# Graph attention layer followed by eight-head self-attention with layer normalisation

A Trainium2 kernel in raw Bass, and a series of changes to it. Each change is traced through the code, then its result is given.

The kernel takes 128 graphs in 32 groups of four, and `over_groups` runs a software pipeline in which iteration `t` computes the graph-attention layer and the Q and K projections of group `t + 1` (`front`) beside the multi-head attention and layer norm of group `t` (`attn`). The sync queue loads and stores, TensorE does all matrix products and transposes, ScalarE the exponentials and most PSUM copies, VectorE the reductions and normalisation, and GpSimd the adjacency products and the inverse deviation. The eight PSUM banks are two each for scores, transposed probabilities and `f_ps`, plus `ot_ps` and `y_ps`. The `f_ps` banks are reused in the order of `FRONT0` and `FRONT1`, counted by `f_filled` and `f_drained`. The other working buffers are ordered by these counts and by semaphores that count groups, or slices with `n = G * t + s`.

## The inputs

The reference program's inputs, by name, type and shape:

~~~text
x: float32 [128, 128, 256]
adj: float32 [128, 128, 128]
L0_gnn_fc_w: float32 [256, 256]
L0_gnn_fc_b: float32 [256]
L0_gnn_q_w: float32 [1, 256]
L0_gnn_q_b: float32 [1]
L0_gnn_k_w: float32 [1, 256]
L0_gnn_k_b: float32 [1]
L1_gnn_Wq: float32 [256, 256]
L1_gnn_bq: float32 [256]
L1_gnn_Wk: float32 [256, 256]
L1_gnn_bk: float32 [256]
L1_gnn_Wv: float32 [256, 256]
L1_gnn_bv: float32 [256]
L1_gnn_Wo: float32 [256, 256]
L1_gnn_bo: float32 [256]
L1_gnn_gamma: float32 [256]
L1_gnn_beta: float32 [256]
~~~

## The kernel

This version passes the check below.

~~~python
from contextlib import ExitStack
import concourse.bass as bass
from concourse import mybir
B, N, D = 128, 128, 256
H = 8
DK = D // H
P = 128
C = D // P
HC = H // C
G = 4
T = B // G
NEG = -1.0e9
SLOPE = 0.01
CLIP = 1e-8
EPS = 1e-5
SCALE = float(DK) ** -0.5
F32 = mybir.dt.float32
ALU = mybir.AluOpType
ACT = mybir.ActivationFunctionType
AX_X = mybir.AxisListType.X
FRONT0 = ["V01", "fp1", "fp3", "V23", "AV01", "x1T01", "Q0", "K0"]
FRONT1 = ["fp0", "fp2", "kb", "ET", "AV23", "x1T23", "Q1", "K1"]
NEXT0 = [n for n in FRONT0 if n[0] != "V"]
OWN0 = [n for n in FRONT0 if n[0] == "V"]
def gat_then_attention(nc, x, xT, adj, fc_w, fc_wT, fc_b, q_w, q_b, k_w, k_b,
                       WqT, bq, WkT, bk, WvT, bv, WoT, bo, gamma, beta, out):
    with ExitStack() as ctx:
        def sb(name, *shape):
            return ctx.enter_context(nc.sbuf_tensor(name, [P, *shape], F32))
        def bank(name):
            return ctx.enter_context(nc.psum_tensor(name, [P, 512], F32))
        def sem(name):
            return ctx.enter_context(nc.semaphore(name))
        ident = sb("ident", P)
        ones = sb("ones", P)
        halves = sb("halves", 1)
        fcw_nat = sb("fcw_nat", C, D)
        fcw = sb("fcw", C, D + 2)
        qk_w = sb("qk_w", C, 2)
        fcb_col = sb("fcb_col", C)
        qkb = sb("qkb", 2)
        fcb = sb("fcb", D + 2)
        wq, wk, wv, wo = (sb(n, C, D) for n in ("wq", "wk", "wv", "wo"))
        bq_col, bk_col, bv_col = (sb(n, C) for n in ("bq_col", "bk_col", "bv_col"))
        bq_scaled = sb("bq_scaled", C)
        bo_row, gamma_row, beta_row = (sb(n, D) for n in ("bo_row", "gamma_row", "beta_row"))
        x_in = sb("x_in", G, D)
        xT_in = sb("xT_in", G, C, N)
        adj_in = sb("adj_in", G, N)
        mask = sb("mask", G, N)
        fp = sb("fp", G, D + 2)
        logit = sb("logit", G, N)
        leaky = sb("leaky", G, N)
        neg_max0 = sb("neg_max0", G)
        neg_leaky_max = sb("neg_leaky_max", G)
        exp0 = sb("exp0", G, N)
        sum0 = sb("sum0", G)
        rinv0 = sb("rinv0", G)
        exp0T = sb("exp0T", G, N)
        x1 = sb("x1", G, D)
        x1T = sb("x1T", G, C, N)
        resid = sb("resid", G, D)
        adj_clip = sb("adj_clip", G, N)
        QT = sb("QT", C, G, N)
        KT = sb("KT", C, G, HC, N)
        V = sb("V", G, D)
        neg_max = sb("neg_max", H)
        probs = sb("probs", 2, H, N)
        sums = sb("sums", H)
        rinv = sb("rinv", H)
        probsT = sb("probsT", H, N)
        OT = sb("OT", C, N)
        y = sb("y", D)
        stats = sb("stats", 6)
        mean_var = sb("mean_var", 2)
        var_eps = sb("var_eps", 1)
        rstd = sb("rstd", 1)
        centred = sb("centred", D)
        out_sb = sb("out_sb", G, D)
        s_ps = [bank("s_ps0"), bank("s_ps1")]
        pt_ps = [bank("pt_ps0"), bank("pt_ps1")]
        f_ps = [bank("f_ps0"), bank("f_ps1")]
        ot_ps = bank("ot_ps")
        y_ps = bank("y_ps")
        weights_loaded = sem("weights_loaded")
        ident_step = sem("ident_step")
        consts_ready = sem("consts_ready")
        kt_zeroed = sem("kt_zeroed")
        fold_filled = sem("fold_filled")
        fold_copied = sem("fold_copied")
        bias_step = sem("bias_step")
        bq_ready = sem("bq_ready")
        x_loaded, xT_loaded, adj_loaded = sem("x_loaded"), sem("xT_loaded"), sem("adj_loaded")
        f_filled = [sem("f_filled0"), sem("f_filled1")]
        f_drained = [sem("f_drained0"), sem("f_drained1")]
        mask_ready = sem("mask_ready")
        leaky_ready = sem("leaky_ready")
        max0_ready = sem("max0_ready")
        neg_leaky_ready = sem("neg_leaky_ready")
        exp0_ready = sem("exp0_ready")
        rinv0_ready = sem("rinv0_ready")
        resid_ready = sem("resid_ready")
        clip_ready = sem("clip_ready")
        s_filled = [sem("s_filled0"), sem("s_filled1")]
        max_ready = [sem("max_ready0"), sem("max_ready1")]
        exp_ready = [sem("exp_ready0"), sem("exp_ready1")]
        masked_ready = [sem("masked_ready0"), sem("masked_ready1")]
        sum_ready = [sem("sum_ready0"), sem("sum_ready1")]
        rinv_ready = [sem("rinv_ready0"), sem("rinv_ready1")]
        probs_ready = [sem("probs_ready0"), sem("probs_ready1")]
        pt_filled = [sem("pt_filled0"), sem("pt_filled1")]
        pt_copied = [sem("pt_copied0"), sem("pt_copied1")]
        ot_filled, ot_copied = sem("ot_filled"), sem("ot_copied")
        y_filled, y_ready = sem("y_filled"), sem("y_ready")
        stats_ready, var_ready = sem("stats_ready"), sem("var_ready")
        eps_added, rstd_ready = sem("eps_added"), sem("rstd_ready")
        centred_ready, out_ready = sem("centred_ready"), sem("out_ready")
        out_stored = [sem(f"out_stored{s}") for s in range(G)]
        x_g = x.rearrange("(t g) n d -> t n g d", g=G)
        xT_g = xT.rearrange("(t g) (c p) n -> t p g c n", g=G, p=P)
        adj_g = adj.rearrange("(t g) n m -> t n g m", g=G)
        out_g = out.rearrange("(t g) n d -> t g n d", g=G)
        def at_least(eng, semaphore, value):
            if not (isinstance(value, int) and value <= 0):
                eng.wait_ge(semaphore, value)
        def wait_apart(eng, semaphore, value):
            eng.wait_ge(weights_loaded, 16 * len(WEIGHTS))
            eng.wait_ge(semaphore, value)
        def use0(name, t, front, attn):
            order = FRONT0 if front and attn else NEXT0 if front else OWN0
            return (0 if isinstance(t, int) and t < 0 else len(NEXT0) + len(FRONT0) * t) + order.index(name)
        def use1(name, t):
            return len(FRONT1) * (t + 1) + FRONT1.index(name)
        def over_groups(eng, iteration):
            iteration(-1, True, False)
            iteration(0, True, True)
            with eng.Fori(1, T - 1) as t:
                iteration(t, True, True)
            iteration(T - 1, False, True)
        WEIGHTS = [
            (fcw_nat[:, :, :], fc_w.rearrange("(c p) n -> p c n", p=P)),
            (fcw[:, :, 0:D], fc_wT.rearrange("(c p) n -> p c n", p=P)),
            (wq[:, :, :], WqT.rearrange("(c p) n -> p c n", p=P)),
            (wk[:, :, :], WkT.rearrange("(c p) n -> p c n", p=P)),
            (wv[:, :, :], WvT.rearrange("(c p) n -> p c n", p=P)),
            (wo[:, :, :], WoT.rearrange("(c p) n -> p c n", p=P)),
            (qk_w[:, :, 0], q_w.rearrange("a (c p) -> p (a c)", p=P)),
            (qk_w[:, :, 1], k_w.rearrange("a (c p) -> p (a c)", p=P)),
            (fcb_col[:, :], fc_b.rearrange("(c p) -> p c", p=P)),
            (bq_col[:, :], bq.rearrange("(c p) -> p c", p=P)),
            (bk_col[:, :], bk.rearrange("(c p) -> p c", p=P)),
            (bv_col[:, :], bv.rearrange("(c p) -> p c", p=P)),
            (fcb[:, 0:D], fc_b.partition_broadcast(P)),
            (bo_row[:, :], bo.partition_broadcast(P)),
            (gamma_row[:, :], gamma.partition_broadcast(P)),
            (beta_row[:, :], beta.partition_broadcast(P)),
            (qkb[:, 0:1], q_b.partition_broadcast(P)),
            (qkb[:, 1:2], k_b.partition_broadcast(P)),
        ]
        block = ctx.enter_context(nc.Block())
        @block.sync
        def _(sp):
            for dst, src in WEIGHTS:
                sp.dma_start(dst, src, allow_slow_non_contiguous=True).then_inc(weights_loaded, 16)
            def load_xT(u):
                if isinstance(u, int) and u == 1:
                    sp.wait_ge(f_filled[0], NEXT0.index("fp3") + 1)
                elif not isinstance(u, int) or u > 1:
                    sp.wait_ge(f_filled[0], use0("fp3", u - 2, True, True) + 1)
                sp.dma_start(xT_in[:, :, :, :], xT_g[u]).then_inc(xT_loaded, 16)
            def load_x(u):
                if not (isinstance(u, int) and u == 0):
                    sp.wait_ge(f_drained[1], use1("AV23", u - 2) + 1)
                sp.dma_start(x_in[:, :, :], x_g[u]).then_inc(x_loaded, 16)
            def load_adj(u):
                at_least(sp, clip_ready, u)
                sp.dma_start(adj_in[:, :, :], adj_g[u]).then_inc(adj_loaded, 16)
            def store(t, s):
                sp.wait_ge(out_ready, G * t + s + 1)
                sp.dma_start(out_g[t, s], out_sb[:, s, :]).then_inc(out_stored[s], 16)
            def iteration(t, load, attn):
                if load:
                    load_xT(t + 2)
                if attn:
                    store(t, 0)
                if load:
                    load_x(t + 2)
                if attn:
                    store(t, 1)
                    store(t, 2)
                if load:
                    load_adj(t + 2)
                if attn:
                    store(t, 3)
            load_xT(0)
            load_x(0)
            load_adj(0)
            iteration(-1, True, False)
            iteration(0, True, True)
            with sp.Fori(1, T - 2) as t:
                iteration(t, True, True)
            iteration(T - 2, False, True)
            iteration(T - 1, False, True)
            for s in range(G):
                sp.wait_ge(out_stored[s], 16 * T)
        @block.tensor
        def _(pe):
            mm, tr = nc.tensor.matmul, nc.tensor.transpose
            pe.wait_ge(weights_loaded, 16 * len(WEIGHTS))
            pe.wait_ge(consts_ready, 1)
            for c in range(C):
                for o in range(C):
                    mm(y_ps[:, 2 * c:2 * c + 2], fcw_nat[:, o, c * P:(c + 1) * P], qk_w[:, o, :],
                       start=(o == 0), stop=(o == C - 1))
            for o in range(C):
                last = mm(y_ps[:, 4:6], fcb_col[:, o:o + 1].to_broadcast([P, P]), qk_w[:, o, :],
                          start=(o == 0), stop=(o == C - 1))
            last.then_inc(fold_filled, 1)
            pe.wait_ge(fold_copied, 2)
            def iteration(t, front, attn):
                u = t + 1
                def fill0(name):
                    n = use0(name, t, front, attn)
                    at_least(pe, f_drained[0], n)
                    return n
                def fill1(name):
                    n = use1(name, t)
                    at_least(pe, f_drained[1], n)
                    return n
                def projected(g):
                    b = 1 - g % 2
                    (fill1 if b else fill0)(f"fp{g}")
                    for c in range(C):
                        last = mm(f_ps[b][:, 0:D + 2], xT_in[:, g, c, :], fcw[:, c, :],
                                  start=(c == 0), stop=(c == C - 1))
                    last.then_inc(f_filled[b], 1)
                def values(name, g0):
                    fill0(name)
                    for g in (g0, g0 + 1):
                        for c in range(C):
                            last = mm(f_ps[0][:, (g - g0) * D:(g - g0 + 1) * D], x1T[:, g, c, :], wv[:, c, :],
                                      start=(c == 0), stop=(c == C - 1))
                    last.then_inc(f_filled[0], 1)
                def scores(s):
                    n = G * t + s
                    for h2 in range(C):
                        at_least(pe, exp_ready[h2], n)
                        mm(s_ps[h2][:, :], QT[:, h2, s, :], KT[:, h2, s, :, :],
                           start=True, stop=True).then_inc(s_filled[h2], 1)
                def transpose_probs(s):
                    n = G * t + s
                    for h2 in range(C):
                        at_least(pe, pt_copied[h2], n)
                        pe.wait_ge(probs_ready[h2], n + 1)
                        for h in range(HC):
                            last = tr(pt_ps[h2][:, h * N:(h + 1) * N], probs[:, s % 2, h2 * HC + h, :], ident[:, :])
                        last.then_inc(pt_filled[h2], 1)
                def attend(s):
                    n = G * t + s
                    at_least(pe, ot_copied, n)
                    if s == 0:
                        pe.wait_ge(f_drained[0], use0("V01", t, front, attn) + 1)
                    if s == 2:
                        pe.wait_ge(f_drained[0], use0("V23", t, front, attn) + 1)
                    for h2 in range(C):
                        pe.wait_ge(pt_copied[h2], n + 1)
                        for h in range(HC):
                            f0 = (h2 * HC + h) * DK
                            last = mm(ot_ps[h * DK:(h + 1) * DK, h2 * N:(h2 + 1) * N], V[:, s, f0:f0 + DK],
                                      probsT[:, h2 * HC + h, :], start=True, stop=True)
                    last.then_inc(ot_filled, 1)
                def project_out(s):
                    n = G * t + s
                    at_least(pe, y_ready, n)
                    pe.wait_ge(ot_copied, n + 1)
                    for c in range(C):
                        last = mm(y_ps[:, 0:D], OT[:, c, :], wo[:, c, :], start=(c == 0), stop=(c == C - 1))
                    last.then_inc(y_filled, 1)
                def aggregate(g0):
                    b = g0 // 2
                    (fill1 if b else fill0)("AV23" if b else "AV01")
                    for g in (g0, g0 + 1):
                        last = mm(f_ps[b][:, (g - g0) * D:(g - g0 + 1) * D], exp0T[:, g, :], fp[:, g, 0:D],
                                  start=True, stop=True)
                    last.then_inc(f_filled[b], 1)
                def transpose_x1(g0):
                    b = g0 // 2
                    (fill1 if b else fill0)("x1T23" if b else "x1T01")
                    for g in (g0, g0 + 1):
                        for c in range(C):
                            last = tr(f_ps[b][:, ((g - g0) * C + c) * N:((g - g0) * C + c + 1) * N],
                                      x1[:, g, c * P:(c + 1) * P], ident[:, :])
                    last.then_inc(f_filled[b], 1)
                def project(name, w, o):
                    (fill1 if o else fill0)(name)
                    for c in range(C):
                        last = mm(f_ps[o][:, :], w[:, c, o * P:(o + 1) * P], x1T[:, :, c, :],
                                  start=(c == 0), stop=(c == C - 1))
                    last.then_inc(f_filled[o], 1)
                if attn:
                    pe.wait_ge(f_drained[0], (len(NEXT0) + len(FRONT0) * t))
                    pe.wait_ge(f_drained[1], len(FRONT1) * (t + 1))
                    scores(0)
                    values("V01", 0)
                if front:
                    pe.wait_ge(xT_loaded, 16 * (u + 1))
                    for g in range(G):
                        projected(g)
                if attn:
                    scores(1)
                    transpose_probs(0)
                if front:
                    fill1("kb")
                    pe.wait_ge(f_drained[0], use0("fp3", t, front, attn) + 1)
                    for g in range(G):
                        last = mm(f_ps[1][:, g * N:(g + 1) * N], fp[:, g, D + 1:D + 2].to_broadcast([P, P]),
                                  ident[:, :], start=True, stop=True)
                    last.then_inc(f_filled[1], 1)
                if attn:
                    values("V23", 2)
                    attend(0)
                    project_out(0)
                    scores(2)
                    transpose_probs(1)
                if front:
                    fill1("ET")
                    for g in range(G):
                        pe.wait_ge(exp0_ready, G * u + g + 1)
                        last = tr(f_ps[1][:, g * N:(g + 1) * N], exp0[:, g, :], ident[:, :])
                    last.then_inc(f_filled[1], 1)
                    pe.wait_ge(f_drained[1], use1("ET", t) + 1)
                    aggregate(0)
                if attn:
                    attend(1)
                if front:
                    aggregate(2)
                if attn:
                    project_out(1)
                if front:
                    transpose_x1(0)
                    transpose_x1(2)
                if attn:
                    scores(3)
                    transpose_probs(2)
                if front:
                    pe.wait_ge(f_drained[0], use0("x1T01", t, front, attn) + 1)
                    pe.wait_ge(f_drained[1], use1("x1T23", t) + 1)
                    project("Q0", wq, 0)
                if attn:
                    attend(2)
                if front:
                    project("Q1", wq, 1)
                if attn:
                    project_out(2)
                if front:
                    project("K0", wk, 0)
                if attn:
                    transpose_probs(3)
                if front:
                    project("K1", wk, 1)
                if attn:
                    attend(3)
                    project_out(3)
            over_groups(pe, iteration)
        @block.scalar
        def _(act):
            fn = nc.scalar.activation
            def iteration(t, front, attn):
                u = t + 1
                def exp_half(s, h2):
                    act.wait_ge(max_ready[h2], G * t + s + 1)
                    for h in range(HC):
                        last = fn(probs[:, s % 2, h2 * HC + h, :], s_ps[h2][:, h * N:(h + 1) * N], ACT.Exp,
                                  bias=neg_max[:, h2 * HC + h:h2 * HC + h + 1])
                    last.then_inc(exp_ready[h2], 1)
                def copy_pt(s):
                    act.wait_ge(pt_filled[0], G * t + s + 1)
                    fn(probsT[:, 0:HC, :], pt_ps[0][:, :], ACT.Copy).then_inc(pt_copied[0], 1)
                def copy_ot(s):
                    act.wait_ge(ot_filled, G * t + s + 1)
                    for c in range(C):
                        last = fn(OT[:, c, :], ot_ps[:, c * N:(c + 1) * N], ACT.Identity, bias=bv_col[:, c:c + 1])
                    last.then_inc(ot_copied, 1)
                def copy_v(name, g0):
                    act.wait_ge(f_filled[0], use0(name, t, front, attn) + 1)
                    fn(V[:, g0:g0 + 2, :], f_ps[0][:, :], ACT.Copy).then_inc(f_drained[0], 1)
                def copy_q(o):
                    act.wait_ge(f_filled[o], (use1("Q1", t) if o else use0("Q0", t, front, attn)) + 1)
                    fn(QT[:, o, :, :], f_ps[o][:, :], ACT.Identity, bias=bq_scaled[:, o:o + 1],
                       scale=SCALE).then_inc(f_drained[o], 1)
                def copy_k(o):
                    act.wait_ge(f_filled[o], (use1("K1", t) if o else use0("K0", t, front, attn)) + 1)
                    for h in range(HC):
                        q = slice(h * DK, (h + 1) * DK)
                        last = fn(KT[q, o, :, h, :], f_ps[o][q, :], ACT.Identity, bias=bk_col[q, o:o + 1])
                    last.then_inc(f_drained[o], 1)
                if attn:
                    exp_half(0, 0)
                    exp_half(0, 1)
                    copy_v("V01", 0)
                    exp_half(1, 0)
                    copy_pt(0)
                    exp_half(1, 1)
                    copy_v("V23", 2)
                    copy_ot(0)
                if front:
                    act.wait_ge(leaky_ready, u + 1)
                    act.wait_ge(neg_leaky_ready, u + 1)
                    for g in range(G):
                        fn(exp0[:, g, :], leaky[:, g, :], ACT.Exp, bias=neg_leaky_max[:, g:g + 1],
                           accum_out=sum0[:, g:g + 1]).then_inc(exp0_ready, 1)
                if attn:
                    exp_half(2, 0)
                    copy_pt(1)
                    exp_half(2, 1)
                if front:
                    act.wait_ge(f_filled[1], use1("ET", t) + 1)
                    fn(exp0T[:, :, :], f_ps[1][:, :], ACT.Copy).then_inc(f_drained[1], 1)
                if attn:
                    copy_ot(1)
                if front:
                    act.wait_ge(f_filled[0], use0("x1T01", t, front, attn) + 1)
                    fn(x1T[:, 0:2, :, :], f_ps[0][:, :], ACT.Copy).then_inc(f_drained[0], 1)
                    act.wait_ge(f_filled[1], use1("x1T23", t) + 1)
                    fn(x1T[:, 2:4, :, :], f_ps[1][:, :], ACT.Copy).then_inc(f_drained[1], 1)
                if attn:
                    exp_half(3, 0)
                    copy_pt(2)
                    exp_half(3, 1)
                if front:
                    copy_q(0)
                if attn:
                    copy_ot(2)
                if front:
                    copy_q(1)
                    copy_k(0)
                if attn:
                    copy_pt(3)
                if front:
                    copy_k(1)
                if attn:
                    copy_ot(3)
            act.wait_ge(weights_loaded, 16 * len(WEIGHTS))
            fn(bq_scaled[:, :], bq_col[:, :], ACT.Copy, scale=SCALE).then_inc(bq_ready, 1)
            act.wait_ge(bq_ready, 1)
            act.wait_ge(kt_zeroed, 1)
            over_groups(act, iteration)
        @block.vector
        def _(dve):
            v = nc.vector
            def iteration(t, front, attn):
                u = t + 1
                def row_max(s):
                    for h2 in range(C):
                        dve.wait_ge(s_filled[h2], G * t + s + 1)
                        v.tensor_reduce(neg_max[:, h2 * HC:(h2 + 1) * HC],
                                        s_ps[h2][:, :].rearrange("p (h n) -> p h n", h=HC), AX_X, ALU.max,
                                        negate=True).then_inc(max_ready[h2], 1)
                def row_sum(s, h2):
                    n = G * t + s
                    hs = slice(h2 * HC, (h2 + 1) * HC)
                    dve.wait_ge(masked_ready[h2], n + 1)
                    v.tensor_reduce(sums[:, hs], probs[:, s % 2, hs, :], AX_X, ALU.add).then_inc(sum_ready[h2], 1)
                    dve.wait_ge(sum_ready[h2], n + 1)
                    v.reciprocal(rinv[:, hs], sums[:, hs]).then_inc(rinv_ready[h2], 1)
                def copy_pt(s):
                    dve.wait_ge(pt_filled[1], G * t + s + 1)
                    v.tensor_copy(probsT[:, HC:H, :],
                                  pt_ps[1][:, :].rearrange("p (h n) -> p h n", h=HC)).then_inc(pt_copied[1], 1)
                def project_drain(g):
                    b = 1 - g % 2
                    name = f"fp{g}"
                    dve.wait_ge(f_filled[b], (use1(name, t) if b else use0(name, t, front, attn)) + 1)
                    v.tensor_tensor(fp[:, g, :], f_ps[b][:, 0:D + 2], fcb[:, :], ALU.add).then_inc(f_drained[b], 1)
                def add_residual(s):
                    n = G * t + s
                    dve.wait_ge(y_filled, n + 1)
                    if s == 0:
                        dve.wait_ge(resid_ready, t + 1)
                    v.tensor_tensor(y[:, :], y_ps[:, 0:D], resid[:, s, :], ALU.add).then_inc(y_ready, 1)
                    dve.wait_ge(y_ready, n + 1)
                    v.bn_stats(stats[:, :], y[:, :]).then_inc(stats_ready, 1)
                    wait_apart(dve, stats_ready, n + 1)
                    at_least(dve, rstd_ready, n)
                    v.bn_aggr(mean_var[:, :], stats[:, :]).then_inc(var_ready, 1)
                def normalise(s):
                    n = G * t + s
                    dve.wait_ge(var_ready, n + 1)
                    v.scalar_tensor_tensor(centred[:, :], y[:, :], mean_var[:, 0:1], gamma_row[:, :],
                                           ALU.subtract, ALU.mult).then_inc(centred_ready, 1)
                    dve.wait_ge(centred_ready, n + 1)
                    dve.wait_ge(rstd_ready, n + 1)
                    at_least(dve, out_stored[s], 16 * t)
                    v.scalar_tensor_tensor(out_sb[:, s, :], centred[:, :], rstd[:, 0:1], beta_row[:, :],
                                           ALU.mult, ALU.add).then_inc(out_ready, 1)
                def first_layer(g0):
                    b = g0 // 2
                    dve.wait_ge(f_filled[b], (use1("AV23", t) if b else use0("AV01", t, front, attn)) + 1)
                    if g0 == 0:
                        dve.wait_ge(rinv0_ready, u + 1)
                        at_least(dve, resid_ready, u)
                        dve.wait_ge(x_loaded, 16 * (u + 1))
                    for g in (g0, g0 + 1):
                        last = v.scalar_tensor_tensor(x1[:, g, :], f_ps[b][:, (g - g0) * D:(g - g0 + 1) * D],
                                                      rinv0[:, g:g + 1], x_in[:, g, :], ALU.mult, ALU.add)
                    last.then_inc(f_drained[b], 1)
                if attn:
                    row_max(0)
                    row_sum(0, 0)
                if front:
                    project_drain(0)
                if attn:
                    row_sum(0, 1)
                if front:
                    for g in range(1, G):
                        project_drain(g)
                if attn:
                    row_max(1)
                    copy_pt(0)
                    row_sum(1, 0)
                if front:
                    dve.wait_ge(f_filled[1], use1("kb", t) + 1)
                    dve.wait_ge(mask_ready, u + 1)
                    dve.wait_ge(f_drained[0], use0("fp3", t, front, attn) + 1)
                    dve.wait_ge(f_drained[1], use1("fp2", t) + 1)
                    for g in range(G):
                        last = v.scalar_tensor_tensor(logit[:, g, :], f_ps[1][:, g * N:(g + 1) * N],
                                                      fp[:, g, D:D + 1], mask[:, g, :], ALU.add, ALU.add)
                    last.then_inc(f_drained[1], 1)
                    dve.wait_ge(f_drained[1], use1("kb", t) + 1)
                    v.tensor_reduce(neg_max0[:, :], logit[:, :, :], AX_X, ALU.max, negate=True).then_inc(max0_ready, 1)
                    v.scalar_tensor_tensor(leaky[:, :, :], logit[:, :, :], SLOPE, logit[:, :, :],
                                           ALU.mult, ALU.max).then_inc(leaky_ready, 1)
                    dve.wait_ge(max0_ready, u + 1)
                    v.scalar_tensor_tensor(neg_leaky_max[:, :], neg_max0[:, :], SLOPE, neg_max0[:, :],
                                           ALU.mult, ALU.min).then_inc(neg_leaky_ready, 1)
                if attn:
                    row_sum(1, 1)
                    add_residual(0)
                    normalise(0)
                    row_max(2)
                    copy_pt(1)
                    row_sum(2, 0)
                if front:
                    dve.wait_ge(exp0_ready, G * (u + 1))
                    v.reciprocal(rinv0[:, :], sum0[:, :]).then_inc(rinv0_ready, 1)
                    first_layer(0)
                if attn:
                    row_sum(2, 1)
                if front:
                    first_layer(2)
                if attn:
                    add_residual(1)
                    normalise(1)
                    row_max(3)
                    copy_pt(2)
                    row_sum(3, 0)
                    row_sum(3, 1)
                    add_residual(2)
                    normalise(2)
                    copy_pt(3)
                    add_residual(3)
                    normalise(3)
            v.memset(KT[:, :, :, :, :], 0.0).then_inc(kt_zeroed, 1)
            dve.wait_ge(weights_loaded, 16 * len(WEIGHTS))
            dve.wait_ge(fold_filled, 1)
            v.tensor_copy(fcw[:, :, D:D + 2],
                          y_ps[:, 0:4].rearrange("p (c w) -> p c w", c=C)).then_inc(fold_copied, 1)
            v.tensor_tensor(fcb[:, D:D + 2], y_ps[:, 4:6], qkb[:, :], ALU.add).then_inc(fold_copied, 1)
            dve.wait_ge(fold_copied, 2)
            over_groups(dve, iteration)
        @block.gpsimd
        def _(pool):
            g_ = nc.gpsimd
            def iteration(t, front, attn):
                u = t + 1
                def mask_probs(s):
                    for h2 in range(C):
                        hs = slice(h2 * HC, (h2 + 1) * HC)
                        pool.wait_ge(exp_ready[h2], G * t + s + 1)
                        g_.tensor_tensor(probs[:, s % 2, hs, :], probs[:, s % 2, hs, :],
                                         adj_clip[:, s:s + 1, :].to_broadcast([P, HC, N]),
                                         ALU.mult).then_inc(masked_ready[h2], 1)
                def scale_probs(s):
                    for h2 in range(C):
                        hs = slice(h2 * HC, (h2 + 1) * HC)
                        pool.wait_ge(rinv_ready[h2], G * t + s + 1)
                        g_.tensor_tensor(probs[:, s % 2, hs, :], probs[:, s % 2, hs, :],
                                         rinv[:, hs].unsqueeze(2).to_broadcast([P, HC, N]),
                                         ALU.mult).then_inc(probs_ready[h2], 1)
                def inverse_deviation(s):
                    n = G * t + s
                    wait_apart(pool, var_ready, n + 1)
                    g_.tensor_scalar(var_eps[:, :], mean_var[:, 1:2], EPS, None, ALU.add).then_inc(eps_added, 1)
                    pool.wait_ge(eps_added, n + 1)
                    at_least(pool, out_ready, n)
                    g_.tensor_tensor(rstd[:, :], var_eps[:, :], halves[:, :], ALU.pow).then_inc(rstd_ready, 1)
                if attn:
                    pool.wait_ge(clip_ready, t + 1)
                    mask_probs(0)
                    scale_probs(0)
                if front:
                    pool.wait_ge(adj_loaded, 16 * (u + 1))
                    if not (isinstance(u, int) and u == 0):
                        pool.wait_ge(f_drained[1], use1("kb", t - 1) + 1)
                if attn:
                    g_.tensor_tensor(resid[:, :, :], x1[:, :, :],
                                     bo_row[:, :].unsqueeze(1).to_broadcast([P, G, D]),
                                     ALU.add).then_inc(resid_ready, 1)
                if front:
                    g_.tensor_scalar(mask[:, :, :], adj_in[:, :, :], 1.0, -NEG, ALU.subtract,
                                     ALU.mult).then_inc(mask_ready, 1)
                if attn:
                    mask_probs(1)
                    scale_probs(1)
                    inverse_deviation(0)
                    mask_probs(2)
                    scale_probs(2)
                    inverse_deviation(1)
                    mask_probs(3)
                    scale_probs(3)
                    inverse_deviation(2)
                    inverse_deviation(3)
                if front:
                    g_.tensor_scalar(adj_clip[:, :, :], adj_in[:, :, :], CLIP, None, ALU.max).then_inc(clip_ready, 1)
            g_.memset(ident[:, :], 0.0).then_inc(ident_step, 1)
            g_.memset(ones[:, :], 1.0)
            g_.memset(halves[:, :], -0.5).then_inc(ident_step, 1)
            pool.wait_ge(ident_step, 2)
            g_.affine_select(out=ident[:, :], in_=ident[:, :], compare_op=ALU.not_equal, fill=1.0, base=0,
                             pattern=[[-1, P]], channel_multiplier=1).then_inc(consts_ready, 1)
            pool.wait_ge(consts_ready, 1)
            pool.wait_ge(weights_loaded, 16 * len(WEIGHTS))
            over_groups(pool, iteration)
_INS = ["x", "xT", "adj", "fc_w", "fc_wT", "fc_b", "q_w", "q_b", "k_w", "k_b",
        "WqT", "bq", "WkT", "bk", "WvT", "bv", "WoT", "bo", "gamma", "beta"]
def kernel(x, adj, L0_gnn_fc_w, L0_gnn_fc_b, L0_gnn_q_w, L0_gnn_q_b, L0_gnn_k_w, L0_gnn_k_b,
           L1_gnn_Wq, L1_gnn_bq, L1_gnn_Wk, L1_gnn_bk, L1_gnn_Wv, L1_gnn_bv, L1_gnn_Wo, L1_gnn_bo,
           L1_gnn_gamma, L1_gnn_beta):
    import numpy as np
    import concourse.bacc as bacc
    from concourse.bass_utils import run_bass_kernel_spmd
    given = dict(
        x=x, xT=np.transpose(np.asarray(x), (0, 2, 1)), adj=adj,
        fc_w=L0_gnn_fc_w, fc_wT=np.asarray(L0_gnn_fc_w).T, fc_b=L0_gnn_fc_b,
        q_w=L0_gnn_q_w, q_b=L0_gnn_q_b, k_w=L0_gnn_k_w, k_b=L0_gnn_k_b,
        WqT=np.asarray(L1_gnn_Wq).T, bq=L1_gnn_bq, WkT=np.asarray(L1_gnn_Wk).T, bk=L1_gnn_bk,
        WvT=np.asarray(L1_gnn_Wv).T, bv=L1_gnn_bv, WoT=np.asarray(L1_gnn_Wo).T, bo=L1_gnn_bo,
        gamma=L1_gnn_gamma, beta=L1_gnn_beta,
    )
    nc = bacc.Bacc("TRN2", target_bir_lowering=False, num_devices=1)
    arrays, args = {}, []
    for name in _INS:
        a = np.ascontiguousarray(given[name])
        arrays[f"in_{name}"] = a
        args.append(nc.dram_tensor(f"in_{name}", a.shape, mybir.dt.from_np(a.dtype), kind="ExternalInput").ap())
    out = nc.dram_tensor("out", (B, N, D), F32, kind="ExternalOutput").ap()
    gat_then_attention(nc, *args, out)
    r = run_bass_kernel_spmd(nc, [arrays], core_ids=[0])
    return r.results[0]["out"]
~~~

## The check

Each version is built for the chip and then run in the instruction-level simulator with its race detector on. The run must end, and the outputs must be finite and agree with the reference within bounds. A version can fail by a data race (a PSUM bank conflict among them), a semaphore race, a deadlock, NaN or inf, wrong values, a read of memory that it has not written, or a refusal by the build. The simulator fills memory that was never written with NaN and refuses most reads of bytes that still belong to an earlier tile.

## Change 1, to the kernel above

~~~diff
--- before.py
+++ after.py
@@ -340,22 +340,20 @@
                     transpose_x1(0)
                     transpose_x1(2)
                 if attn:
-                    scores(3)
-                    transpose_probs(2)
+                    project_out(1)
+                    attend(2)
                 if front:
                     pe.wait_ge(f_drained[0], use0("x1T01", t, front, attn) + 1)
                     pe.wait_ge(f_drained[1], use1("x1T23", t) + 1)
                     project("Q0", wq, 0)
-                if attn:
-                    attend(2)
-                if front:
                     project("Q1", wq, 1)
                 if attn:
+                    transpose_probs(3)
                     project_out(2)
                 if front:
                     project("K0", wk, 0)
                 if attn:
-                    transpose_probs(3)
+                    attend(3)
                 if front:
                     project("K1", wk, 1)
                 if attn:
~~~

In the tensor queue, `scores(3)` and `transpose_probs(2)` give way to `project_out(1)` and `attend(2)`, and `transpose_probs(3)` and an `attend(3)` are placed earlier. Two things are to be checked: whether every `pt_copied` value that `attend` waits for is produced by a transpose issued ahead of it, and whether `ot_filled` and `y_filled` rise once per slice, as their consumers count.

At `t = 0` the transposes ahead of `attend(2)` are `transpose_probs(0)` and `transpose_probs(1)`, which bring `pt_copied[0]` to 2. `attend(2)` waits for `n + 1` = 3, and `transpose_probs(3)` lies behind it in the same queue. The tensor queue therefore stops there, before the two `attend(3)` calls can raise `ot_filled` twice for one slice.

Ahead of that stop, `project_out(1)` now stands twice, with the two `transpose_x1` calls between. Both copies wait for `y_ready` of 1 and `ot_copied` of 2, so what lets the first pass lets the second pass too. The first raises `y_filled` to 2; the second rewrites `y_ps[:, 0:D]` and raises it to 3.

VectorE still reaches `add_residual(1)`, since `scores(2)`, `transpose_probs(1)` and `aggregate(2)` were issued earlier. It waits for `y_filled` of 2, which the first copy supplies, and reads `y_ps`. Nothing orders that read against the second copy's matmuls. By the Trainium skill (PSUM — Partial Sum Buffer), a TensorE write and a VectorE read of one bank and quadrant at once collide. This race precedes the stall because the second copy is issued before `attend(2)`.

Verdict: it fails with a data race.

Result: the version failed with a data race.

~~~text
PsumBankConflict: PSUM bank conflict (core 0): DVE READ(y_ps) and the earlier PE WRITE(y_ps) both use PSUM bank 7, partitions 0-31, and nothing orders them: the earlier instruction is PE instruction #122 and engine DVE is only synchronized with PE instructions through #112. Two engines may not access one 2048-byte PSUM bank within the same 32-partition quadrant at the same time, reads included and whether or not their bytes overlap (here partitions 0-127 on PE and 0-127 on DVE): the bank is one single-ported RAM per partition and the hardware does not arbitrate. On trn2 the NEFF runs to completion and NRT reports TRAINIUM_NC_ERROR_TYPE_PSUM_COLLISION (NRT_EXEC_COMPLETED_WITH_ERR, code 1004), a colliding read can return corrupted data and a colliding Activation or DVE write is mostly dropped; measured for every pairing of a PE write, an Activation read or write and a DVE read or write in one block, clean across quadrants and across banks. Order the two with a semaphore wait, or put them on different banks. (neuron-cc's scheduler fences such pairs, in a pass concourse does not run; Tile serializes the accesses to each PSUM bank.)
[cut]
~~~

## Change 2, to the kernel above

~~~diff
--- before.py
+++ after.py
@@ -596,18 +596,15 @@
                     at_least(pool, out_ready, n)
                     g_.tensor_tensor(rstd[:, :], var_eps[:, :], halves[:, :], ALU.pow).then_inc(rstd_ready, 1)
                 if attn:
-                    pool.wait_ge(clip_ready, t + 1)
                     mask_probs(0)
                     scale_probs(0)
-                if front:
-                    pool.wait_ge(adj_loaded, 16 * (u + 1))
-                    if not (isinstance(u, int) and u == 0):
-                        pool.wait_ge(f_drained[1], use1("kb", t - 1) + 1)
-                if attn:
                     g_.tensor_tensor(resid[:, :, :], x1[:, :, :],
                                      bo_row[:, :].unsqueeze(1).to_broadcast([P, G, D]),
                                      ALU.add).then_inc(resid_ready, 1)
                 if front:
+                    if not (isinstance(u, int) and u == 0):
+                        wait_apart(pool, f_drained[1], use1("kb", t - 1) + 1)
+                    wait_apart(pool, adj_loaded, 16 * (u + 1))
                     g_.tensor_scalar(mask[:, :, :], adj_in[:, :, :], 1.0, -NEG, ALU.subtract,
                                      ALU.mult).then_inc(mask_ready, 1)
                 if attn:
~~~

The change drops the `clip_ready` wait ahead of `mask_probs(0)` and moves the `adj_loaded` and `f_drained[1]` waits behind the `resid` instruction, issuing them through `wait_apart`. Two things are to be checked: whether the `resid` instruction reads `x1` only after `first_layer` has finished writing it, and whether `mask_probs` reads `adj_clip` only after the `tensor_scalar` that fills it has completed.

`first_layer(0)` and `first_layer(2)` write `x1` for group `t` in iteration `t - 1`, and their drains count as `AV01` and `AV23`. Iteration `t` of the tensor queue opens by waiting for `f_drained[0]` of 6 + 8t and `f_drained[1]` of 8(t + 1), which cover every drain of iteration `t - 1`. `scores(0)`, `row_max(0)` and `exp_half(0, 0)` follow, and `mask_probs(0)` waits for the resulting `exp_ready[0]`. The `resid` instruction stands behind that wait, so its read of `x1` is ordered.

`adj_clip` is written by the last GpSimd instruction of iteration -1, which raises `clip_ready` to 1. The next GpSimd instruction, in iteration 0, is `mask_probs(0)`, which reads `adj_clip` and waits only for `exp_ready[0]` of 1. The chain behind that count never passes through `clip_ready`; `load_adj(1)` does wait for it, but the `adj_loaded` wait comes after the read.

The Trainium skill (GPSIMD Engine Reference) states that completion gates only what waits on the semaphore, not the next Pool instruction. It reports stale reads across cores, and here each core reads its own 16 partitions, so the rule broken is the race detector's: the read is unordered with the write.

Verdict: it fails with a data race.

Result: the version failed with a data race.

~~~text
RaceCondition: Single-core race (core 0)
READ(adj_clip) without proper synchronization with prior op WRITE(adj_clip) which is Pool instruction #11, but this READ is only synchronized with Pool instructions through #10.
Prior Instruction I-1656 :  PL TensorScalarPtr out=[dt.float32@adj_clip_set:[[512, 128], [1, 512]]] in=[dt.float32@adj_in_set:[[512, 128], [1, 512]], 0.00000001] op0=AluOpType.max reverse0=False op1=AluOpType.bypass reverse1=False apply_transpose=False is_tensor_scalar_addr=False is_scalar_tensor_tensor=False is_tensor_tensor_scan=False negate_second_output=False  update:S[clip_ready]++1
[cut]
~~~

## Change 3, to the kernel above

This one passes the check and is taken as given; later changes start from it.

~~~diff
--- before.py
+++ after.py
@@ -480,7 +480,7 @@
                     v.tensor_tensor(y[:, :], y_ps[:, 0:D], resid[:, s, :], ALU.add).then_inc(y_ready, 1)
                     dve.wait_ge(y_ready, n + 1)
                     v.bn_stats(stats[:, :], y[:, :]).then_inc(stats_ready, 1)
-                    wait_apart(dve, stats_ready, n + 1)
+                    dve.wait_ge(stats_ready, n + 1)
                     at_least(dve, rstd_ready, n)
                     v.bn_aggr(mean_var[:, :], stats[:, :]).then_inc(var_ready, 1)
                 def normalise(s):
~~~

## Change 4, on top of change 3

~~~diff
--- before.py
+++ after.py
@@ -590,15 +590,17 @@
                                          ALU.mult).then_inc(probs_ready[h2], 1)
                 def inverse_deviation(s):
                     n = G * t + s
-                    wait_apart(pool, var_ready, n + 1)
+                    pool.wait_ge(var_ready, n + 1)
                     g_.tensor_scalar(var_eps[:, :], mean_var[:, 1:2], EPS, None, ALU.add).then_inc(eps_added, 1)
                     pool.wait_ge(eps_added, n + 1)
                     at_least(pool, out_ready, n)
                     g_.tensor_tensor(rstd[:, :], var_eps[:, :], halves[:, :], ALU.pow).then_inc(rstd_ready, 1)
                 if attn:
-                    pool.wait_ge(clip_ready, t + 1)
                     mask_probs(0)
                     scale_probs(0)
+                    g_.tensor_tensor(resid[:, :, :], x1[:, :, :],
+                                     bo_row[:, :].unsqueeze(1).to_broadcast([P, G, D]),
+                                     ALU.add).then_inc(resid_ready, 1)
                 if front:
                     pool.wait_ge(adj_loaded, 16 * (u + 1))
                     if not (isinstance(u, int) and u == 0):
~~~

The change makes the `var_ready` wait in `inverse_deviation` a plain one, removes the `clip_ready` wait before `mask_probs(0)`, and adds a `resid` instruction after `scale_probs(0)`. Two things are to be checked: whether `mask_probs` reads `adj_clip` only after its write has completed, and whether the increments of `resid_ready` match the counts at which `add_residual` and `first_layer` take `resid` and `x1` as free to use.

The `tensor_scalar` that closes GpSimd iteration -1 writes `adj_clip` and raises `clip_ready` to 1. The next GpSimd instruction is `mask_probs(0)` of iteration 0, which multiplies `probs` by `adj_clip` and waits only for `exp_ready[0]` of 1. That count comes from `scores(0)`, `row_max(0)` and `exp_half(0, 0)`, none of which waits for `clip_ready`. The `adj_loaded` wait, which does depend on it through `load_adj(1)`, stands later in the queue. Pool completion gates only semaphore waiters (the Trainium skill, GPSIMD Engine Reference), so the read is unordered with the write. Each core reads back its own 16 partitions, where the page reports stale reads across cores; the rule broken is the race detector's.

With two `resid` instructions per iteration, `resid_ready` rises by 2, while `add_residual(0)` and `first_layer(0)` each wait for `t + 1`. At `t = 0` the first increment meets both waits, so they no longer cover the second instruction. What still covers it is `row_sum(1, 0)`, ahead of both on VectorE: it waits for the `masked_ready[0]` of `mask_probs(1)`, which GpSimd issues behind the second `resid`. In any case `mask_probs(0)` stands ahead of both `resid` instructions, so the race on `adj_clip` is met first.

Verdict: it fails with a data race.

Result: the version failed with a data race.

~~~text
RaceCondition: Single-core race (core 0)
READ(adj_clip) without proper synchronization with prior op WRITE(adj_clip) which is Pool instruction #11, but this READ is only synchronized with Pool instructions through #10.
Prior Instruction I-1643 :  PL TensorScalarPtr out=[dt.float32@adj_clip_set:[[512, 128], [1, 512]]] in=[dt.float32@adj_in_set:[[512, 128], [1, 512]], 0.00000001] op0=AluOpType.max reverse0=False op1=AluOpType.bypass reverse1=False apply_transpose=False is_tensor_scalar_addr=False is_scalar_tensor_tensor=False is_tensor_tensor_scan=False negate_second_output=False  update:S[clip_ready]++1
[cut]
~~~
